# A change to a kernel

A Trainium2 kernel in raw Bass. Each change is traced through the code before it is run; then its result is given, and at the end why.

## The inputs

The reference program's inputs, by name, type and shape:

~~~text
x: float32 [4, 256, 256]
ctx_512: float32 [4, 256, 64]
g_xattn: float32 [1]
g_ffn: float32 [1]
L0_xattn_W0: float32 [8, 64, 32]
L0_xattn_a_self0: float32 [8, 32]
L0_xattn_a_neigh0: float32 [8, 32]
L0_xattn_b0: float32 [8, 32]
L0_xattn_W1: float32 [8, 256, 32]
L0_xattn_a_self1: float32 [8, 32]
L0_xattn_a_neigh1: float32 [8, 32]
L0_xattn_b1: float32 [8, 32]
L0_ffn_w_router: float32 [8, 256]
L0_ffn_wg: float32 [8, 640, 256]
L0_ffn_wu: float32 [8, 640, 256]
L0_ffn_wd: float32 [8, 256, 640]
L0_ffn_sg: float32 [2, 640, 256]
L0_ffn_su: float32 [2, 640, 256]
L0_ffn_sd: float32 [2, 256, 640]
~~~

## The kernel

This version passes the check below. Parts that the changes do not touch are left out, as marked.

~~~python
import itertools
from contextlib import ExitStack
import concourse.bass as bass
from concourse import mybir
F32 = mybir.dt.float32
BF16 = mybir.dt.bfloat16
U32 = mybir.dt.uint32
I32 = mybir.dt.int32
ALU = mybir.AluOpType
ACT = mybir.ActivationFunctionType
AX = mybir.AxisListType
P = 128
B, N, D = 4, 256, 256
F_IN = 64
HEADS, FO = 8, 32
E, NSH, I = 8, 2, 640
T = B * N
HV = N // P
TT = T // P
KC = D // P
IC = I // P
TOPK = 2
SLOT_TILES = TOPK * TT + E - 1
REGION = T + P
REGIONS = E + 1
ROW = D + 8
W_COL, ID_COL = D, D + 1
QUAD = 4
UNITS = HV * HEADS // QUAD
LAYERS = 2
LEAK = 0.2
MASK = 1e10
EPS = 1e-5
BIG = 3.0e38
GU = 2 * I
W_GU, W_DOWN = KC * GU, IC * D
W_EXP = W_GU + W_DOWN
SHARED_AT = E * W_EXP
SHARED_DOWN_AT = SHARED_AT + NSH * W_GU
GATE_CHUNKS = ((0, 256), (256, 256), (512, 128))
SIDES = 2
KINDS = 2
T_ROWS = KINDS * HEADS
T_AT, S_AT, WA_COLS = 0, T_ROWS, T_ROWS + HEADS
A_COLS = SIDES * HEADS
RAMPS = 17
BATCHES = 2
BT = TT // BATCHES
PIECES = NSH * IC
DOWNS = ((0, 0), (0, 1), (1, 0), (1, 1))
FILL_ORDER = tuple(range(PIECES + len(DOWNS)))
SLOTS_IN = 6
RING = 3
WEIGHTS_AHEAD = 2
PEELED = 4
ROUTED_LOOPS = (SLOT_TILES - WEIGHTS_AHEAD - PEELED) // SLOTS_IN
QUADS = HEADS // QUAD
ORDER = ((0, 0), (1, 0), (2, 0), (0, 1), (3, 0), (1, 1), (2, 1), (3, 1))
STREAM = len(ORDER)
ALL_UNITS = STREAM * UNITS
LAST = STREAM - 1
PAIR = 2
AHEAD = 4
def second_layer(L):
    return 0 <= L < STREAM and ORDER[L][1] == 1
def step_after(n, steps):
    return UNITS * (ORDER.index((n, 1)) + 1) + steps
TURN_X_NORM = {step_after(n, UNITS - 1): n for n in range(PAIR)}
COPY_X_NORM = {step_after(n, UNITS): n for n in range(PAIR)}
CHOOSE = {step_after(PAIR - 1, UNITS + 1 + k): k for k in range(TOPK)}
def routers_before(w):
    return sum(1 for at in COPY_X_NORM if at < w)
def layer_of(n, layer):
    return ORDER.index((n, layer))
def nodes_at(L):
    ready = UNITS * (L - 2) + 1
    if ORDER[L][1] == 1:
        ready = max(ready, UNITS * (layer_of(ORDER[L][0], 0) + 1) + 2)
    return ready
NODES_AT = {nodes_at(L): L for L in range(PAIR, STREAM)}
FIRST_FILL = step_after(0, UNITS)
SECOND_FILL = step_after(1, UNITS)
def filler_slots(w):
    if w < FIRST_FILL:
        return ()
    if w < SECOND_FILL:
        first = 2 * (w - FIRST_FILL) - 1
        return tuple((0, FILL_ORDER[s]) if 0 <= s < len(FILL_ORDER) else None for s in (first, first + 1))
    first = 2 * (w - SECOND_FILL) - 1
    return tuple((1, s) if s >= 0 else None for s in (first, first + 1))
FILLED = 2 * (ALL_UNITS - SECOND_FILL) - 1
def piece_bank(n, i):
    return (PIECES * (n - 1) + i) % 3 if n > 0 else i % 2
def gate_col(i):
    c0, cw = GATE_CHUNKS[i * P // 256]
    return 2 * c0 + i * P - c0, 2 * c0 + cw + i * P - c0
def build(nc, x, ctx_t, w0, w1, w0_t, w1_t, a_cols, gates, bias_t, w_router, w_routed, w_shared, t_rows, slots, out):
    with ExitStack() as stack:
        def sb(name, shape, dt=F32):
            return stack.enter_context(nc.sbuf_tensor(name, shape, dt))[(slice(None),) * len(shape)]
        def bank(name, shape, dt=F32):
            return stack.enter_context(nc.psum_tensor(name, shape, dt))[(slice(None),) * len(shape)]
        def sem(name):
            return stack.enter_context(nc.semaphore(name))
        weights = sb("weights", [P, (E + NSH) * W_EXP])
        ring = [weights[:, SHARED_AT + i * W_GU:SHARED_AT + (i + 1) * W_GU] for i in range(RING)]
        late_rows = [[sb(f"rows{n}{k}", [P, HV, ROW]) for k in range(TOPK)] for n in range(PAIR, B)]
# ... lines 108 to 111 left out
        tanh_gates = sb("tanh_gates", [P, 2])
        hidden = sb("hidden", [P, NSH * IC * N])
        hid_shared = hidden.rearrange("p (e i n) -> p e i n", e=NSH, i=IC)
        hid_t = hidden[:, 0:2 * I].rearrange("p (s i) -> p s i", s=2)
        gate_tanh = sb("gate_tanh", [P, 3, N])
        gate_silu = sb("gate_silu", [P, 3, N])
        y_sb = sb("y_sb", [P, HV, D])
        tile_in = sb("tile_in", [P, SLOTS_IN, ROW])
        tile_t = sb("tile_t", [P, 2, KC, P])
        w1_sb = sb("w1_sb", [P, KC, D])
        wa_sb = sb("wa_sb", [P, 1 + KC, WA_COLS])
        LATE = 7
        scratch_at = [(E - LATE) * W_EXP]
        def carve(shape, dt=F32):
            n = 1
            for s in shape[1:]:
                n *= s
            n = n if dt == F32 else (n + 1) // 2
            a = scratch_at[0]
            scratch_at[0] = a + n
            assert scratch_at[0] <= E * W_EXP
            v = weights[:, a:a + n]
            if dt != F32:
                v = v.bitcast(dt)
            if len(shape) == 3:
                v = v.rearrange("p (a b) -> p a b", a=shape[1])
            return v
        x_in = [carve([P, HV, D]) if n < PAIR else sb(f"x_in{n}", [P, HV, D]) for n in range(B)]
        spare_in = tile_in.rearrange("p s r -> p (s r)")
        spare_t = tile_t.rearrange("p s k n -> p (s k n)")
        mask = [carve([P, HV, D]) for n in range(PAIR)] + [
            spare_in[:, n * HV * D:(n + 1) * HV * D].rearrange("p (h d) -> p h d", h=HV) for n in range(B - PAIR)]
        ctx_sb = [carve([P, N]) for c in range(PAIR)]
        w0_sb = carve([P, D])
        w0_t_sb = carve([P, KC, F_IN])
        w1_t_sb = carve([P, KC, D])
        a_sb = carve([P, LAYERS * KC, A_COLS])
        gates_sb = carve([P, 2])
        t_wide = [carve([P, QUADS * KINDS, QUAD * N]) for c in range(PAIR)]
        t_few = [carve([P, N]) for c in range(PAIR)]
        s_cols = [carve([P, HV, HEADS]) for c in range(PAIR)]
        feat = [carve([P, HV, D]) for c in range(PAIR)]
        logits = carve([P, AHEAD, QUAD * N])
        probs_t = carve([P, 2, QUAD * HV * P])
        neg_max = carve([P, AHEAD, QUAD])
        sums = carve([P, PAIR, HV * HEADS])
        o_inv = carve([P, HV * HEADS])
        invb = carve([P, QUADS, N])
        bias = carve([P, 3, LAYERS * QUADS])
        stats = [carve([P, HV, 8]) for c in range(PAIR)]
        att = carve([P, QUADS, N])
        inv_wide = att.rearrange("p a (h f) -> p (a h) f", f=FO)
        elu = [carve([P, QUADS, N]) for c in range(PAIR)]
        h0_t = [carve([P, KC, N]) for n in range(PAIR)] + [
            v.rearrange("p (k n) -> p k n", k=KC) for v in (spare_in[:, 2 * HV * D:3 * HV * D], spare_t)]
        rows = [[carve([P, HV, ROW]) for k in range(TOPK)] for n in range(PAIR)] + late_rows
        def bias_col(kind, layer, quad):
            a = layer * QUADS + quad
            return bias[:, kind, a:a + 1]
        ps_c = bank("ps_c", [P, 2, 512])
        ps_pt = bank("ps_pt", [P, QUAD * HV * P])
        ps_y = ps_pt.rearrange("p (h c d) -> p h c d", h=HV, c=PAIR)
        ps_f = bank("ps_f", [P, 512])
        ps_t = bank("ps_t", [P, 512])
        ps_o = bank("ps_o", [P, 512])
# ... lines 177 to 184 left out
        ld_expert = [sem(f"ld_expert{e}") for e in range(E)]
# ... lines 186 to 198 left out
        bent_ready, max_ready = sem("bent_ready"), sem("max_ready")
        probs_ready, probs_turned = sem("probs_ready"), sem("probs_turned")
        probs_copied = sem("probs_copied")
        o_ready, o_read, exp_ready = sem("o_ready"), sem("o_read"), sem("exp_ready")
        sums_inverted, invb_turned, invb_copied = sem("sums_inverted"), sem("invb_turned"), sem("invb_copied")
        h0_ready, h1_ready, h1_turned, h1_read = sem("h0_ready"), sem("h1_ready"), sem("h1_turned"), sem("h1_read")
        ld_bias, bias_ready = sem("ld_bias"), sem("bias_ready")
        x_norm_ready, x_norm_turned, x_norm_copied = sem("x_norm_ready"), sem("x_norm_turned"), sem("x_norm_copied")
        rows_copied, router_ready, router_exped = sem("rows_copied"), sem("router_ready"), sem("router_exped")
        both_ready, ranks_ready, ranks_read = sem("both_ready"), sem("ranks_ready"), sem("ranks_read")
        sent_ready, st_early_rows, st_late_rows = sem("sent_ready"), sem("st_early_rows"), sem("st_late_rows")
        gu_ready, tanh_ready, silu_ready, hid_ready = sem("gu_ready"), sem("tanh_ready"), sem("silu_ready"), sem("hid_ready")
        y_ready, y_saved, st_base = sem("y_ready"), sem("y_saved"), sem("st_base")
        fill_step, st_fill, table_ready = sem("fill_step"), sem("st_fill"), sem("table_ready")
        r_gu, r_tanh, r_silu, r_hid = sem("r_gu"), sem("r_tanh"), sem("r_silu"), sem("r_hid")
        r_y, r_ysb = sem("r_y"), sem("r_ysb")
        r_ld = [sem(f"r_ld{i}") for i in range(SLOTS_IN)]
        r_xt, r_xtc, r_add = sem("r_xt"), sem("r_xtc"), sem("r_add")
        router_exp = sb("router_exp", [P, BT, E])
        score_r = sb("score_r", [P, BT, E])
        sel = sb("sel", [P, TOPK, BT * E])
        both_bf = sb("both_bf", [P, BT * E], BF16)
# ... lines 221 to 223 left out
        before = sb("before", [P, BT * E])
# ... lines 225 to 248 left out
        def _(sp):
            def load_ctx(n):
                sp.dma_start(ctx_sb[n % PAIR][0:F_IN, :], ctx_t[n]).then_inc(ld_ctx[n % PAIR], 16)
            def load_x(n):
                sp.dma_start(x_in[n], x[n * N:(n + 1) * N, :].rearrange("(h p) d -> p h d", p=P)).then_inc(ld_x[n], 16)
            sp.dma_start(a_sb, a_cols.rearrange("(c p) a -> p c a", p=P)).then_inc(ld_a, 16)
            load_x(0)
# ... lines 256 to 260 left out
            sp.dma_start(w1_sb, w1.rearrange("(k p) n -> p k n", p=P)).then_inc(ld_w1, 16)
            sp.dma_start(bias[:, 0, :], bias_t).then_inc(ld_bias, 16)
            sp.dma_start(router_w, w_router.rearrange("(k p) e -> p k e", p=P)).then_inc(ld_router, 16)
            for n in range(PAIR, B):
                load_x(n)
            def spread_rows(L):
                c = L % PAIR
                sp.wait_ge(t_copied, L)
                sp.dma_start(t_rows[L], t_few[c][0:T_ROWS, :]).then_inc(st_t, 16)
                if L >= PAIR:
                    sp.wait_ge(max_ready, UNITS * (L - 1))
                sp.wait_ge(st_t, 16 * L)
                for quad in range(QUADS):
                    half = KINDS * QUAD
                    src = t_rows[L, quad * half:(quad + 1) * half, :].rearrange("(o r) n -> o (r n)", o=1)
                    sp.dma_start(t_wide[c][:, quad * KINDS:(quad + 1) * KINDS, :].rearrange("p k n -> p (k n)"),
                                 src.to_broadcast([P, half * N])).then_inc(ld_t[c][quad], 16)
            sp.wait_ge(feat_ready, 1)
            load_ctx(2)
            spread_rows(1)
            sp.wait_ge(feat_ready, 2)
            load_ctx(3)
            spread_rows(2)
            sp.dma_start(weights[:, SHARED_AT:SHARED_AT + NSH * W_EXP], w_shared).then_inc(ld_shared, 16)
            spread_rows(3)
            sp.wait_ge(fill_step, 3)
            fill = pad_row.rearrange("p (o r) -> p o r", o=1).to_broadcast([P, REGION // P, ROW])
            sp.dma_start(slots[E * REGION:(E + 1) * REGION, :].rearrange("(k p) r -> p k r", p=P), fill).then_inc(st_fill, 16)
            sp.dma_start(out[T:T + P, :], zero_row).then_inc(st_fill, 16)
            for e in range(E - LATE):
                sp.dma_start(weights[:, e * W_EXP:(e + 1) * W_EXP], w_routed[e]).then_inc(ld_expert[e], 16)
            for L in range(4, STREAM):
                spread_rows(L)
            def load_tile(j, slot):
                row = sp.value_load(row_i[0:1, bass.ds(j, 1)], min_val=0, max_val=REGION * REGIONS - P)
                sp.dma_start(tile_in[:, slot, :], slots[bass.ds(row, P), :]).then_inc(r_ld[slot], 16)
            sp.wait_ge(x_norm_ready, HV * B)
            sp.wait_ge(y_saved, PAIR)
            sp.wait_ge(st_early_rows, 16 * TOPK * HV * PAIR)
            for e in range(E - LATE, E):
                sp.dma_start(weights[:, e * W_EXP:(e + 1) * W_EXP], w_routed[e]).then_inc(ld_expert[e], 16)
            sp.wait_ge(st_late_rows, 16 * TOPK * HV * (B - PAIR))
            sp.wait_ge(st_fill, 16 * 2)
            sp.wait_ge(st_pads, 16 * E)
            sp.wait_ge(table_ready, 1)
            for j in range(SLOTS_IN):
                load_tile(j, j)
            FULL = SLOT_TILES // SLOTS_IN - 1
            with sp.Fori(1, 1 + FULL) as q:
                for s in range(SLOTS_IN):
# ... lines 311 to 318 left out
        def _(pool):
# ... lines 320 to 338 left out
            for n in range(B):
                for k in range(TOPK):
                    pool.memset(rows[n][k][:, :, ID_COL + 1:ROW], 0.0).then_inc(ramp_ready, 1)
            def power(nth, c):
                if 0 < nth < B:
                    pool.wait_ge(squares_ready, nth)
                    pool.tensor_scalar(stats[c][:, :, 7:8], stats[c][:, :, 7:8], 1.0 / D, EPS, ALU.mult, ALU.add).then_inc(var_step, 1)
                    pool.wait_ge(var_step, nth)
                else:
                    pool.wait_ge(var_ready, 1 if nth == 0 else nth - B + 2)
                pool.tensor_tensor(stats[c][:, :, 7:8], stats[c][:, :, 7:8], minus_half.rearrange("p (a o) -> p a o", o=1),
                                   ALU.pow).then_inc(inv_ready, 1)
            def copy_rows(n):
                pool.wait_ge(x_norm_ready, HV * n + HV)
                pool.sem_inc(pool_passed, 1)
                pool.tensor_copy(rows[n][1][:, :, 0:D], rows[n][0][:, :, 0:D]).then_inc(rows_copied, 1)
            def send_rows(n):
                pool.wait_ge(sent_ready, n // PAIR + 1)
                pool.sem_inc(pool_passed, 1)
                for k in range(TOPK):
                    for half in range(HV):
                        pool.indirect_dma_start(
                            out=slots, out_offset=bass.IndirectOffsetOnAxis(ap=pos[:, n // PAIR, k, n % PAIR * HV + half:n % PAIR * HV + half + 1], axis=0),
                            in_=rows[n][k][:, half, :], in_offset=None).then_inc(st_early_rows if n < PAIR else st_late_rows, 16)
            def make_mask(n, c):
                pool.wait_ge(inv_ready, n + 1)
                for half in range(HV):
                    pool.tensor_scalar(mask[n][:, half, :], x_in[n][:, half, :], stats[c][:, half, 6:7], stats[c][:, half, 7:8],
                                       ALU.subtract, ALU.mult).then_inc(mask_step, 1)
                pool.wait_ge(mask_step, HV * (n + 1))
                pool.tensor_scalar(mask[n], mask[n], 1.0, MASK, ALU.subtract, ALU.mult).then_inc(mask_ready, 1)
# ... lines 370 to 374 left out
                copy_rows(n)
            for n in range(B):
                send_rows(n)
            pool.wait_ge(fill_step, 3)
            pool.wait_ge(pads_ready, 1)
            for e in range(E):
                pool.indirect_dma_start(out=slots, out_offset=bass.IndirectOffsetOnAxis(ap=pad_pos[:, e:e + 1], axis=0),
                                        in_=pad_row, in_offset=None).then_inc(st_pads, 16)
            pool.wait_ge(st_fill, 16 * 2)
            pool.wait_ge(st_base, 16 * B)
            def add_tile(j, slot, y_slot):
                pool.wait_ge(r_ysb, j + 1)
                pool.sem_inc(pool_passed, 1)
                pool.indirect_dma_start(
                    out=out, out_offset=bass.IndirectOffsetOnAxis(ap=tile_in[:, slot, ID_COL:ID_COL + 1].bitcast(U32), axis=0),
                    in_=y_sb[:, y_slot, :], in_offset=None, compute_op=ALU.add).then_inc(r_add, 16)
                pool.wait_ge(r_add, 16 * (j + 1))
            with pool.Fori(0, SLOT_TILES // SLOTS_IN) as q:
                for s in range(SLOTS_IN):
# ... lines 394 to 397 left out
        def _(pe):
            def feature_sources(L):
                n, layer = ORDER[L]
                if layer == 0:
                    v = ctx_sb[n % PAIR]
                    return [(v[0:F_IN, :], w0_sb[0:F_IN, :], wa_sb[0:F_IN, 0, :])]
                return [(h0_t[n][:, k, :], w1_sb[:, k, :], wa_sb[:, 1 + k, :]) for k in range(KC)]
            def sources_ready(L):
                n, layer = ORDER[L]
                if layer == 0:
                    pe.wait_ge(ld_ctx[n % PAIR], 16 * (n // PAIR + 1))
                else:
                    pe.wait_ge(wa_ready, 2)
                    pe.wait_ge(h0_ready, n + 1)
# ... lines 412 to 426 left out
            def sum_columns(layer):
                rows_in = F_IN if layer == 0 else P
                for k in range(1 if layer == 0 else KC):
                    for c in range(KC):
                        lhs = w0_t_sb[:, c, :] if layer == 0 else w1_t_sb[:, c, k * P:(k + 1) * P]
                        mm = pe.matmul(ps_t[0:rows_in, k * A_COLS:(k + 1) * A_COLS], lhs, a_sb[:, layer * KC + c, :],
                                       start=(c == 0), stop=(c == KC - 1))
                mm.then_inc(wa_summed, 1)
            def first_wide(quad):
                v, w, wa = feature_sources(0)[0]
                for i in range(QUAD):
                    a = T_AT + quad * KINDS * QUAD + i
                    mm = pe.matmul(ps_wide[quad][:, i * N:(i + 1) * N], wa[:, a:a + 1].to_broadcast([F_IN, P]), v, start=True, stop=True)
                mm.then_inc(wide_ready, 1)
# ... lines 441 to 453 left out
            def turn(w):
                pe.wait_ge(probs_ready, w + 1)
                if w == 0:
                    pe.wait_ge(wide_copied, QUADS)
                else:
                    pe.wait_ge(probs_copied, w)
                for i in range(QUAD * HV):
                    mm = pe.transpose(ps_pt[:, i * P:(i + 1) * P], logits[:, w % AHEAD, i * P:(i + 1) * P], ident)
                mm.then_inc(probs_turned, 1)
            def weigh(w):
                L, u = w // UNITS, w % UNITS
# ... lines 465 to 477 left out
                if u == UNITS - 1:
                    mm.then_inc(o_ready, 1)
            def turn_rows(src, done):
                for half in range(HV):
                    for k in range(KC):
                        mm = pe.transpose(ps_t[:, (k * HV + half) * P:(k * HV + half + 1) * P],
                                          src[:, half, k * P:(k + 1) * P], ident)
                mm.then_inc(done, 1)
            def spread_inverse(L):
                pe.wait_ge(sums_inverted, L + 1)
                pe.wait_ge(feat_copied, min(L + 2, STREAM))
                if L > 0:
                    pe.wait_ge(invb_copied, L)
                for quad in range(QUADS):
                    for half in range(HV):
                        a = half * HEADS + quad * QUAD
                        v = inv_wide[:, a:a + QUAD, :].rearrange("p h f -> p (h f)")
                        mm = pe.transpose(ps_f[:, quad * N + half * P:quad * N + (half + 1) * P], v, ident)
                mm.then_inc(invb_turned, 1)
            def turn_h1(L):
                n = ORDER[L][0]
                pe.wait_ge(h1_ready, n + 1)
                for half in range(HV):
                    for quad in range(QUADS):
                        mm = pe.transpose(ps_t[:, half * D + quad * P:half * D + (quad + 1) * P],
                                          elu[L % PAIR][:, quad, half * P:(half + 1) * P], ident)
                mm.then_inc(h1_turned, 1)
            def turn_x_norm(n):
                pe.wait_ge(x_norm_ready, HV * (n + 1))
                turn_rows(rows[n][0], x_norm_turned)
            def router(n, dst):
                pe.wait_ge(x_norm_copied, n + 1)
                for half in range(HV):
                    for k in range(KC):
                        mm = pe.matmul(dst[:, half * E:(half + 1) * E], x_norm_t[n % PAIR][:, k, half * P:(half + 1) * P],
                                       router_w[:, k, :], start=(k == 0), stop=(k == KC - 1))
                mm.then_inc(router_ready, 1)
            def ranks(b, dst):
                pe.wait_ge(both_ready, b + 1)
                tiles = [both_bf[:, t * E:(t + 1) * E] for t in range(BT)]
                for t in range(BT):
                    pe.matmul(dst[:, t * E:(t + 1) * E], below, tiles[t], start=True, stop=(t == 0))
                    for i in range(t):
                        pe.matmul(dst[:, t * E:(t + 1) * E], ones_bf, tiles[i], start=False, stop=(i == t - 1))
                for t in range(BT):
                    mm = pe.matmul(dst[:, BT * E:(BT + 1) * E], ones_bf, tiles[t], start=(t == 0), stop=(t == BT - 1))
                mm.then_inc(ranks_ready, 1)
            def gate_up(n, i, dst):
                base = SHARED_AT + i // IC * W_GU
                for part, col in enumerate(gate_col(i % IC)):
                    for k in range(KC):
                        a = base + k * GU + col
                        mm = pe.matmul(dst[:, part * N:(part + 1) * N], weights[:, a:a + P],
                                       x_norm_t[n % PAIR][:, k, :], start=(k == 0), stop=(k == KC - 1))
                mm.then_inc(gu_ready, 1)
            def down(n, half, e, dst):
                for i in range(IC):
                    a = SHARED_DOWN_AT + e * W_DOWN + i * D
                    mm = pe.matmul(dst, hid_shared[:, e, i, half * P:(half + 1) * P], weights[:, a:a + D],
                                   start=(e == 0 and i == 0), stop=(e == NSH - 1 and i == IC - 1))
                if half == HV - 1 and e == NSH - 1:
                    mm.then_inc(y_ready, 1)
            def shared_piece(n, i):
                m = PIECES * (n - 1) + i
                if i == 0:
                    pe.wait_ge(x_norm_copied, n + 1)
                if m == 2:
                    pe.wait_ge(y_saved, 1)
                if m >= 3:
                    pe.wait_ge(hid_ready, PIECES * n + i - 2)
                gate_up(n, i, ps_chunk[piece_bank(n, i)])
            def filler(slot):
# ... lines 550 to 560 left out
                else:
                    half, e = DOWNS[piece - PIECES]
                    if piece == PIECES:
                        pe.wait_ge(t_copied, STREAM - 1)
                        pe.wait_ge(s_copied, STREAM)
                    pe.wait_ge(hid_ready, PIECES * n + IC * (e + 1))
# ... lines 567 to 607 left out
            def shared_down(n, e, half):
                pe.wait_ge(hid_ready, PIECES * n + IC * (e + 1))
                if e == 0 and half == 0:
                    pe.wait_ge(probs_copied, ALL_UNITS)
                    if n > PAIR:
                        pe.wait_ge(y_saved, n - 1)
                down(n, half, e, ps_y[:, half, n % PAIR, :])
            weigh(ALL_UNITS - 1)
            turn_x_norm(2)
            shared_piece(1, FILLED)
            pe.wait_ge(invb_copied, STREAM)
            ranks(0, ps_f)
            shared_piece(1, FILLED + 1)
# ... lines 621 to 628 left out
            for i in range(PIECES):
# ... lines 630 to 633 left out
                if i == 4:
                    pe.wait_ge(o_read, STREAM)
                    ranks(1, ps_o)
                if i == 7:
# ... lines 638 to 643 left out
            def turn_in(q, r):
                j = SLOTS_IN * q + r
                pe.wait_ge(r_ld[r % SLOTS_IN], 16 * (q + r // SLOTS_IN + 1))
                if not isinstance(j, int) or j >= 1:
                    pe.wait_ge(r_xtc, j)
                for k in range(KC):
                    mm = pe.transpose(ps_t[:, k * P:(k + 1) * P], tile_in[:, r % SLOTS_IN, k * P:(k + 1) * P], ident)
                mm.then_inc(r_xt, 1)
# ... lines 652 to 666 left out
            def down_at(q, r):
                e = pe.value_load(expert_i[0:1, bass.ds(SLOTS_IN * q + r, 1)], min_val=0, max_val=E - 1)
                return e * W_EXP
            def down_tile(q, r):
                j = SLOTS_IN * q + r
                off = down_at(q, r)
                pe.wait_ge(r_hid, 3 * j + 2)
                if not isinstance(j, int) or j >= 1:
                    pe.wait_ge(r_ysb, j)
                for i in range(IC):
                    if i == IC - 1:
                        pe.wait_ge(r_hid, 3 * j + 3)
                    mm = pe.matmul(ps_o[:, 0:D], hid_t[:, r % 2, i * P:(i + 1) * P],
                                   weights[:, bass.ds(off + (W_GU + i * D), D)], start=(i == 0), stop=(i == IC - 1))
                mm.then_inc(r_y, 1)
            def step(q, r):
                s = SLOTS_IN * q + r
                inner = not isinstance(s, int)
                if inner or s < SLOT_TILES:
                    gate_chunk(q, r, 0)
                if inner or s + 1 < SLOT_TILES:
                    turn_in(q, r + 1)
                if inner or s >= 1:
                    down_tile(q, r - 1)
                if inner or s < SLOT_TILES:
                    gate_chunk(q, r, 1)
                    gate_chunk(q, r, 2)
# ... lines 694 to 699 left out
            step(0, 0)
            pe.wait_ge(y_saved, B)
            for s in range(1, PEELED):
                step(0, s)
# ... lines 704 to 709 left out
        def _(act):
            act.dma_start(w0_t_sb, w0_t.rearrange("(k p) n -> p k n", p=P)).then_inc(ld_w0_t, 16)
            act.dma_start(ctx_sb[0][0:F_IN, :], ctx_t[0]).then_inc(ld_ctx[0], 16)
            act.wait_ge(ld_gates, 16)
            act.activation(tanh_gates, gates_sb, ACT.Tanh).then_inc(gates_ready, 1)
            def copy_features(L):
                act.wait_ge(feat_ready, L + 1)
                if L >= PAIR:
                    act.wait_ge(o_ready, L - PAIR + 1)
                act.activation(feat[L % PAIR].rearrange("p a d -> p (a d)"), ps_f, ACT.Copy).then_inc(feat_copied, 1)
            def mask_stats(n):
                c = n % PAIR
                act.wait_ge(ld_x[n], 16)
                if n >= PAIR:
                    act.wait_ge(mask_ready, n - PAIR + 1)
                for half in range(HV):
                    act.activation(hidden[:, half * D:(half + 1) * D], x_in[n][:, half, :], ACT.Copy,
                                   accum_out=stats[c][:, half, 4:5]).then_inc(moment_step, 1)
                act.wait_ge(moment_step, 2 * HV * (n - 1) + HV)
                act.activation(stats[c][:, :, 6:7], stats[c][:, :, 4:5], ACT.Copy, scale=1.0 / D).then_inc(moment_step, 1)
                act.activation(stats[c][:, :, 5:6], stats[c][:, :, 4:5], ACT.Copy, scale=-1.0 / D).then_inc(moment_step, 1)
                act.wait_ge(moment_step, 2 * HV * n)
                for half in range(HV):
                    ins = act.activation(hidden[:, half * D:(half + 1) * D], x_in[n][:, half, :], ACT.Square,
                                         bias=stats[c][:, half, 5:6], accum_out=stats[c][:, half, 7:8])
                ins.then_inc(squares_ready, 1)
            def copy_first_wide(quad):
                act.wait_ge(wide_ready, quad + 1)
                act.activation(t_wide[0][:, KINDS * quad, :], ps_wide[quad], ACT.Copy)
                act.activation(t_wide[0][:, KINDS * quad + 1, :], ps_wide[quad], ACT.Copy, scale=LEAK).then_inc(wide_copied, 1)
            def copy_nodes(L):
                act.wait_ge(nodes_ready, L + 1)
                if L >= PAIR:
                    act.wait_ge(max_ready, UNITS * (L - 1))
                act.activation(s_cols[L % PAIR].rearrange("p a h -> p (a h)"), ps_n[:, N:N + HV * HEADS], ACT.Copy).then_inc(s_copied, 1)
                if L > PAIR:
                    act.wait_ge(st_t, 16 * (L - PAIR))
                if L > 0:
                    act.activation(t_few[L % PAIR][0:T_ROWS, :], ps_n[0:T_ROWS, 0:N], ACT.Copy).then_inc(t_copied, 1)
            def exponent(w):
                L, u = w // UNITS, w % UNITS
                act.wait_ge(max_ready, w + 1)
                for i in range(QUAD):
                    v = logits[:, w % AHEAD, i * N:(i + 1) * N]
                    s = u * QUAD + i
                    ins = act.activation(v, v, ACT.Exp, bias=neg_max[:, w % AHEAD, i:i + 1], scale=-1.0,
                                         accum_out=sums[:, L % PAIR, s:s + 1])
                ins.then_inc(probs_ready, 1)
            def copy_turned(w):
                act.wait_ge(probs_turned, w + 1)
                act.activation(probs_t[:, w % 2, :], ps_pt, ACT.Copy).then_inc(probs_copied, 1)
            def copy_inverse(L):
                act.wait_ge(invb_turned, L + 1)
                if L > 0:
                    act.wait_ge(o_read, L)
                act.activation(invb.rearrange("p a n -> p (a n)"), ps_f, ACT.Copy).then_inc(invb_copied, 1)
            def elu_exponent(L):
                act.wait_ge(o_read, L + 1)
                for quad in range(QUADS):
                    ins = act.activation(att_exp[:, quad, :], att[:, quad, :], ACT.Exp, bias=bias_col(0, ORDER[L][1], quad))
                ins.then_inc(exp_ready, 1)
            def copy_x_norm(n):
                act.wait_ge(x_norm_turned, n + 1)
                act.activation(x_norm_t[n % PAIR].rearrange("p k n -> p (k n)"), ps_t, ACT.Copy).then_inc(x_norm_copied, 1)
            def router_exponent(n, src):
                act.wait_ge(router_ready, n + 1)
                if n >= PAIR:
                    act.wait_ge(both_ready, 1)
                act.activation(router_exp[:, n % PAIR * HV:n % PAIR * HV + HV, :], src[:, 0:HV * E].rearrange("p (a e) -> p a e", a=HV),
                               ACT.Exp, scale=-1.0).then_inc(router_exped, 1)
            def tanh_piece(n, i, s):
                act.wait_ge(gu_ready, PIECES * n + i + 1)
                act.activation(gate_tanh[:, s, :], ps_chunk[s][:, 0:N], ACT.Tanh, scale=0.5).then_inc(tanh_ready, 1)
            def store_base(n):
                act.wait_ge(y_saved, n + 1)
                act.dma_start(out[n * N:(n + 1) * N, :].rearrange("(h p) d -> p h d", p=P), y_sb).then_inc(st_base, 16)
            mask_stats(1)
            copy_first_wide(0)
            copy_nodes(0)
            copy_first_wide(1)
            copy_nodes(1)
            copy_features(0)
            exponent(0)
            copy_features(1)
            for w in range(ALL_UNITS):
# ... lines 795 to 821 left out
            def shared_tanh(n, i):
                tanh_piece(n, i, piece_bank(n, i))
# ... lines 824 to 839 left out
            def tanh_chunk(s, c):
                cw = GATE_CHUNKS[c][1]
                act.wait_ge(r_gu, 3 * s + c + 1)
                act.activation(gate_tanh[:, c, 0:cw], ps_chunk[c][:, 0:cw], ACT.Tanh, scale=0.5).then_inc(r_tanh, 1)
            def fill_ring(q, r):
                e = act.value_load(expert_i[0:1, bass.ds(SLOTS_IN * q + r, 1)], min_val=0, max_val=E - 1)
                act.activation(ring[r % RING], weights[:, bass.ds(e * W_EXP, W_GU)], ACT.Copy).then_inc(ring_filled, 1)
            def copy_in(q, r):
                act.wait_ge(r_xt, SLOTS_IN * q + r + 1)
                act.activation(tile_t[:, r % 2, :, :].rearrange("p a b -> p (a b)"), ps_t[:, 0:D], ACT.Copy).then_inc(r_xtc, 1)
            def step(q, r):
                s = SLOTS_IN * q + r
                inner = not isinstance(s, int)
                if inner or s < SLOT_TILES:
                    tanh_chunk(s, 0)
                if inner or s + 1 < SLOT_TILES:
                    copy_in(q, r + 1)
                if inner or s + WEIGHTS_AHEAD < SLOT_TILES:
                    fill_ring(q, r + WEIGHTS_AHEAD)
                if inner or s < SLOT_TILES:
                    tanh_chunk(s, 1)
                    tanh_chunk(s, 2)
            for e in range(E):
                act.wait_ge(ld_expert[e], 16)
            act.wait_ge(table_ready, 1)
            fill_ring(0, 0)
# ... lines 866 to 877 left out
        def _(dve):
            count = [0]
            def link(ins):
                count[0] += 1
                ins.then_inc(dstep, 1)
                dve.wait_ge(dstep, count[0])
            def weigh_columns(layer):
                dve.wait_ge(wa_summed, layer + 1)
                if layer == 0:
                    wa, sums_a = wa_sb[0:F_IN, 0:1, :], ps_t[0:F_IN, 0:A_COLS].rearrange("p (k a) -> p k a", k=1)
                else:
                    wa, sums_a = wa_sb[:, 1:1 + KC, :], ps_t[:, 0:KC * A_COLS].rearrange("p (k a) -> p k a", k=KC)
                both = wa[:, :, T_AT:T_AT + T_ROWS].rearrange("p k (q d i) -> p k q d i", q=QUADS, d=KINDS)
                neigh = sums_a[:, :, 0:HEADS].rearrange("p k (q i) -> p k q i", q=QUADS)
                dve.tensor_copy(both[:, :, :, 0, :], neigh)
                dve.tensor_scalar(both[:, :, :, 1, :], neigh, LEAK, None, ALU.mult)
                dve.tensor_scalar(wa[:, :, S_AT:S_AT + HEADS], sums_a[:, :, HEADS:A_COLS], 1.0 - LEAK, None, ALU.mult
                                  ).then_inc(wa_ready, 1)
            def row_stats(src, c, nth):
                for half in range(HV):
                    dve.bn_stats(stats[c][:, half, 0:6], src[:, half, :]).then_inc(bn_ready, 1)
                dve.wait_ge(bn_ready, HV * nth)
                for half in range(HV):
                    ins = dve.bn_aggr(stats[c][:, half, 6:8], stats[c][:, half, 0:6])
                link(ins)
                dve.tensor_scalar(stats[c][:, :, 7:8], stats[c][:, :, 7:8], EPS, None, ALU.add).then_inc(var_ready, 1)
            def first_mask_stats():
                dve.wait_ge(ld_x[0], 16)
                row_stats(x_in[0], 0, 1)
            def bend(w):
                L, u = w // UNITS, w % UNITS
                half, quad, c = u // 2, u % 2, L % PAIR
                if w >= AHEAD:
                    dve.wait_ge(probs_turned, w - AHEAD + 1)
                if u == 0:
                    dve.wait_ge(s_copied, L + 1)
                if L == 0:
                    dve.wait_ge(wide_copied, quad + 1)
                else:
                    dve.wait_ge(ld_t[c][quad], 16 * ((L + 1) // PAIR if c else L // PAIR))
                for i in range(QUAD):
                    h = quad * QUAD + i
# ... lines 920 to 924 left out
            def mask_max(w):
                L, u = w // UNITS, w % UNITS
                n, layer = ORDER[L]
                if u == 0 and layer == 0:
                    dve.wait_ge(mask_ready, n + 1)
                dve.wait_ge(bent_ready, w + 1)
                for i in range(QUAD):
                    v = logits[:, w % AHEAD, i * N:(i + 1) * N]
                    ins = dve.tensor_tensor_reduce(v, v, mask[n][:, u // 2, :], -1.0, BIG, ALU.add, ALU.min,
                                                   neg_max[:, w % AHEAD, i:i + 1])
                ins.then_inc(max_ready, 1)
            def invert_sums(L):
                dve.wait_ge(probs_ready, UNITS * (L + 1))
                link(dve.reciprocal(o_inv, sums[:, L % PAIR, :]))
                dve.tensor_copy(inv_wide, o_inv.rearrange("p (h o) -> p h o", o=1).to_broadcast([P, HV * HEADS, FO])
                                ).then_inc(sums_inverted, 1)
            def divide(L):
                c = L % PAIR
                dve.wait_ge(o_ready, L + 1)
                dve.wait_ge(invb_copied, L + 1)
                dve.tensor_tensor(att, ps_o.rearrange("p (a n) -> p a n", a=QUADS), invb, ALU.mult).then_inc(o_read, 1)
                dve.wait_ge(o_read, L + 1)
                for quad in range(QUADS):
                    ins = dve.tensor_scalar(elu[c][:, quad, :], att[:, quad, :], bias_col(1, ORDER[L][1], quad),
                                            bias_col(2, ORDER[L][1], quad), ALU.max, ALU.add)
                link(ins)
            def end_elu(L):
                n, layer = ORDER[L]
                c = L % PAIR
                dve.wait_ge(exp_ready, L + 1)
                dst, done = (h0_t[n], h0_ready) if layer == 0 else (elu[c], h1_ready)
                dve.scalar_tensor_tensor(out=dst, in0=att_exp, scalar=1.0, in1=elu[c], op0=ALU.min, op1=ALU.add).then_inc(done, 1)
            def add_attention(n):
                dve.wait_ge(h1_turned, n + 1)
                dve.scalar_tensor_tensor(out=x_in[n], in0=ps_t.rearrange("p (h d) -> p h d", h=HV), scalar=tanh_gates[:, 0:1],
                                         in1=x_in[n], op0=ALU.mult, op1=ALU.add).then_inc(h1_read, 1)
                dve.wait_ge(h1_read, n + 1)
                row_stats(x_in[n], n % PAIR, n + 2)
            def normalise(n):
                c = n % PAIR
                dve.wait_ge(inv_ready, B + n + 1)
                for half in range(HV):
                    dve.tensor_scalar(rows[n][0][:, half, 0:D], x_in[n][:, half, :], stats[c][:, half, 6:7], stats[c][:, half, 7:8],
                                      ALU.subtract, ALU.mult).then_inc(x_norm_ready, 1)
            def silu_up(n, ready_tanh, ready_silu, ready_hid, s, w, gate, up, dst):
                dve.wait_ge(ready_tanh, n + 1)
                dve.scalar_tensor_tensor(out=gate_silu[:, s, 0:w], in0=gate_tanh[:, s, 0:w], scalar=1.0, in1=gate,
                                         op0=ALU.add, op1=ALU.mult).then_inc(ready_silu, 1)
                dve.wait_ge(ready_silu, n + 1)
                dve.scalar_tensor_tensor(out=dst, in0=gate_silu[:, s, 0:w], scalar=0.5, in1=up,
                                         op0=ALU.mult, op1=ALU.mult).then_inc(ready_hid, 1)
            def shared_piece(n, i, s):
                silu_up(PIECES * n + i, tanh_ready, silu_ready, hid_ready, s, N, ps_chunk[s][:, 0:N],
                        ps_chunk[s][:, N:2 * N], hid_shared[:, i // IC, i % IC, :])
            def save_base(n, src):
                dve.wait_ge(y_ready, n + 1)
                if n > 0:
                    dve.wait_ge(st_base, 16 * n)
                dve.scalar_tensor_tensor(out=y_sb, in0=src, scalar=tanh_gates[:, 1:2], in1=x_in[n],
                                         op0=ALU.mult, op1=ALU.add).then_inc(y_saved, 1)
            def over_experts(ap):
                return ap.rearrange("p (t o) -> p t o", o=1).to_broadcast([P, BT, E])
            def over_tiles(ap, n=BT):
                return ap.rearrange("p (o e) -> p o e", o=1).to_broadcast([P, n, E])
            def te(ap):
                return ap.rearrange("p (t e) -> p t e", e=E)
            def choose(b, k):
                if k == 0:
# ... lines 993 to 1003 left out
                else:
                    dve.tensor_tensor(both_bf, sel[:, 0, :], sel[:, 1, :], ALU.add).then_inc(both_ready, 1)
            def place(b, src):
                link(dve.tensor_tensor(top_r, best[:, 0, :], best[:, 1, :], ALU.add))
                link(dve.reciprocal(top_r, top_r))
                dve.wait_ge(ranks_ready, b + 1)
                link(dve.tensor_tensor(te(before), te(src[:, 0:BT * E]), over_tiles(next_row), ALU.add))
                dve.tensor_tensor(next_row, next_row, src[:, BT * E:(BT + 1) * E], ALU.add).then_inc(ranks_read, 1)
                dve.wait_ge(ranks_read, b + 1)
                dve.wait_ge(rows_copied, PAIR * (b + 1))
# ... lines 1014 to 1048 left out
            def filled_piece(slot):
                if slot and slot[1] < PIECES:
                    shared_piece(*slot, piece_bank(*slot))
            def tail_piece(n, i):
                shared_piece(n, i, piece_bank(n, i))
# ... lines 1054 to 1115 left out
            def hidden_chunk(q, r, c):
                c0, cw = GATE_CHUNKS[c]
                silu_up(3 * (SLOTS_IN * q + r) + c, r_tanh, r_silu, r_hid, c, cw, ps_chunk[c][:, 0:cw],
                        ps_chunk[c][:, cw:2 * cw], hid_t[:, r % 2, c0:c0 + cw])
            def scale_output(q, r):
                j = SLOTS_IN * q + r
                dve.wait_ge(r_y, j + 1)
                if not isinstance(j, int) or j >= 2:
                    dve.wait_ge(r_add, 16 * (j - 1))
                dve.tensor_scalar(y_sb[:, r % 2, :], ps_o[:, 0:D], tile_in[:, r % SLOTS_IN, W_COL:W_COL + 1], None, ALU.mult
                                  ).then_inc(r_ysb, 1)
            def step(q, r):
                s = SLOTS_IN * q + r
                inner = not isinstance(s, int)
                if inner or s < SLOT_TILES:
                    hidden_chunk(q, r, 0)
                if inner or s >= 1:
                    scale_output(q, r - 1)
                if inner or s < SLOT_TILES:
                    hidden_chunk(q, r, 1)
                    hidden_chunk(q, r, 2)
            step(0, 0)
            dve.wait_ge(st_base, 16 * B)
            for s in range(1, PEELED):
                step(0, s)
            with dve.Fori(0, ROUTED_LOOPS) as q:
                for r in range(PEELED, PEELED + SLOTS_IN):
                    step(q, r)
            for s in range(PEELED + SLOTS_IN * ROUTED_LOOPS, SLOT_TILES + 1):
                step(0, s)
def kernel(x, ctx_512, g_xattn, g_ffn, L0_xattn_W0, L0_xattn_a_self0, L0_xattn_a_neigh0, L0_xattn_b0,
           L0_xattn_W1, L0_xattn_a_self1, L0_xattn_a_neigh1, L0_xattn_b1, L0_ffn_w_router, L0_ffn_wg,
# ... lines 1148 to 1152 left out
    def gate_up_rows(gate, up):
        n = gate.shape[0]
        g = np.asarray(gate).transpose(0, 2, 1).reshape(n, KC, P, I)
        u = np.asarray(up).transpose(0, 2, 1).reshape(n, KC, P, I)
        cols = []
        for c0, cw in GATE_CHUNKS:
            cols += [g[..., c0:c0 + cw], u[..., c0:c0 + cw]]
        return np.concatenate(cols, -1)
    def down_rows(down):
        n = down.shape[0]
        return np.asarray(down).transpose(0, 2, 1).reshape(n, IC, P, D).transpose(0, 2, 1, 3).reshape(n, P, W_DOWN)
    def all_rows(gate, up, down):
        n = gate.shape[0]
        return [gate_up_rows(gate, up).transpose(0, 2, 1, 3).reshape(n, P, W_GU), down_rows(down)]
    def by_head(*sides):
        cols = np.zeros((HEADS, FO, len(sides), HEADS), np.float32)
        for i, a in enumerate(sides):
            for h in range(HEADS):
                cols[h, :, i, h] = np.asarray(a)[h]
        return cols.reshape(HEADS * FO, len(sides) * HEADS)
# ... lines 1173 to 1188 left out
    args = {n: nc.dram_tensor(n, a.shape, mybir.dt.from_np(a.dtype), kind="ExternalInput").ap()
            for n, a in arrays.items()}
    args["t_rows"] = nc.dram_tensor("t_rows", (STREAM, T_ROWS, N), mybir.dt.float32, kind="Internal").ap()
    args["slots"] = nc.dram_tensor("slots", (REGIONS * REGION, ROW), mybir.dt.float32, kind="Internal").ap()
    args["out"] = nc.dram_tensor("out", (T + P, D), mybir.dt.float32, kind="ExternalOutput").ap()
# ... lines 1194 to 1197 left out
~~~

## The check

Each version is built for the chip and then run in the instruction-level simulator with its race detector on. The run must end, and the outputs must be finite and agree with the reference within bounds. A version can fail by a data race, a semaphore race, a deadlock, NaN or inf, wrong values, a read of memory that it has not written, or a refusal by the build. The simulator fills memory that was never written with NaN and refuses most reads of bytes that still belong to an earlier tile.

## Change 1, to the kernel above

~~~diff
--- before.py
+++ after.py
@@ -120,23 +120,22 @@
         tile_t = sb("tile_t", [P, 2, KC, P])
         w1_sb = sb("w1_sb", [P, KC, D])
         wa_sb = sb("wa_sb", [P, 1 + KC, WA_COLS])
-        LATE = 7
-        scratch_at = [(E - LATE) * W_EXP]
-        def carve(shape, dt=F32):
+        FIRST_SCRATCH, FIRST_TAIL = 1, 6
+        scratch_at = {"attention": FIRST_SCRATCH * W_EXP, "tail": FIRST_TAIL * W_EXP}
+        scratch_end = {"attention": FIRST_TAIL * W_EXP, "tail": E * W_EXP}
+        def carve(shape, until="attention"):
             n = 1
             for s in shape[1:]:
                 n *= s
-            n = n if dt == F32 else (n + 1) // 2
-            a = scratch_at[0]
-            scratch_at[0] = a + n
-            assert scratch_at[0] <= E * W_EXP
+            a = scratch_at[until]
+            scratch_at[until] = a + n
+            assert scratch_at[until] <= scratch_end[until]
             v = weights[:, a:a + n]
-            if dt != F32:
-                v = v.bitcast(dt)
             if len(shape) == 3:
                 v = v.rearrange("p (a b) -> p a b", a=shape[1])
             return v
-        x_in = [carve([P, HV, D]) if n < PAIR else sb(f"x_in{n}", [P, HV, D]) for n in range(B)]
+        x_in = [carve([P, HV, D], until="tail") if n < PAIR else sb(f"x_in{n}", [P, HV, D]) for n in range(B)]
+        base_sum = [y_sb if n < PAIR else x_in[n] for n in range(B)]
         spare_in = tile_in.rearrange("p s r -> p (s r)")
         spare_t = tile_t.rearrange("p s k n -> p (s k n)")
         mask = [carve([P, HV, D]) for n in range(PAIR)] + [
@@ -154,17 +153,17 @@
         logits = carve([P, AHEAD, QUAD * N])
         probs_t = carve([P, 2, QUAD * HV * P])
         neg_max = carve([P, AHEAD, QUAD])
-        sums = carve([P, PAIR, HV * HEADS])
-        o_inv = carve([P, HV * HEADS])
-        invb = carve([P, QUADS, N])
-        bias = carve([P, 3, LAYERS * QUADS])
-        stats = [carve([P, HV, 8]) for c in range(PAIR)]
-        att = carve([P, QUADS, N])
+        sums = carve([P, PAIR, HV * HEADS], until="tail")
+        o_inv = carve([P, HV * HEADS], until="tail")
+        invb = carve([P, QUADS, N], until="tail")
+        bias = carve([P, 3, LAYERS * QUADS], until="tail")
+        stats = [carve([P, HV, 8], until="tail") for c in range(PAIR)]
+        att = carve([P, QUADS, N], until="tail")
         inv_wide = att.rearrange("p a (h f) -> p (a h) f", f=FO)
-        elu = [carve([P, QUADS, N]) for c in range(PAIR)]
-        h0_t = [carve([P, KC, N]) for n in range(PAIR)] + [
+        elu = [carve([P, QUADS, N], until="tail") for c in range(PAIR)]
+        h0_t = [carve([P, KC, N], until="tail") for n in range(PAIR)] + [
             v.rearrange("p (k n) -> p k n", k=KC) for v in (spare_in[:, 2 * HV * D:3 * HV * D], spare_t)]
-        rows = [[carve([P, HV, ROW]) for k in range(TOPK)] for n in range(PAIR)] + late_rows
+        rows = [[carve([P, HV, ROW], until="tail") for k in range(TOPK)] for n in range(PAIR)] + late_rows
         def bias_col(kind, layer, quad):
             a = layer * QUADS + quad
             return bias[:, kind, a:a + 1]
@@ -287,18 +286,24 @@
             fill = pad_row.rearrange("p (o r) -> p o r", o=1).to_broadcast([P, REGION // P, ROW])
             sp.dma_start(slots[E * REGION:(E + 1) * REGION, :].rearrange("(k p) r -> p k r", p=P), fill).then_inc(st_fill, 16)
             sp.dma_start(out[T:T + P, :], zero_row).then_inc(st_fill, 16)
-            for e in range(E - LATE):
+            for e in range(FIRST_SCRATCH):
                 sp.dma_start(weights[:, e * W_EXP:(e + 1) * W_EXP], w_routed[e]).then_inc(ld_expert[e], 16)
             for L in range(4, STREAM):
                 spread_rows(L)
             def load_tile(j, slot):
                 row = sp.value_load(row_i[0:1, bass.ds(j, 1)], min_val=0, max_val=REGION * REGIONS - P)
                 sp.dma_start(tile_in[:, slot, :], slots[bass.ds(row, P), :]).then_inc(r_ld[slot], 16)
+            def load_experts(first, last):
+                for e in range(first, last):
+                    sp.dma_start(weights[:, e * W_EXP:(e + 1) * W_EXP], w_routed[e]).then_inc(ld_expert[e], 16)
+            sp.wait_ge(max_ready, ALL_UNITS)
+            sp.wait_ge(probs_turned, ALL_UNITS)
+            sp.wait_ge(o_ready, STREAM)
+            load_experts(FIRST_SCRATCH, FIRST_TAIL)
             sp.wait_ge(x_norm_ready, HV * B)
             sp.wait_ge(y_saved, PAIR)
             sp.wait_ge(st_early_rows, 16 * TOPK * HV * PAIR)
-            for e in range(E - LATE, E):
-                sp.dma_start(weights[:, e * W_EXP:(e + 1) * W_EXP], w_routed[e]).then_inc(ld_expert[e], 16)
+            load_experts(FIRST_TAIL, E)
             sp.wait_ge(st_late_rows, 16 * TOPK * HV * (B - PAIR))
             sp.wait_ge(st_fill, 16 * 2)
             sp.wait_ge(st_pads, 16 * E)
@@ -782,7 +787,7 @@
                 act.activation(gate_tanh[:, s, :], ps_chunk[s][:, 0:N], ACT.Tanh, scale=0.5).then_inc(tanh_ready, 1)
             def store_base(n):
                 act.wait_ge(y_saved, n + 1)
-                act.dma_start(out[n * N:(n + 1) * N, :].rearrange("(h p) d -> p h d", p=P), y_sb).then_inc(st_base, 16)
+                act.dma_start(out[n * N:(n + 1) * N, :].rearrange("(h p) d -> p h d", p=P), base_sum[n]).then_inc(st_base, 16)
             mask_stats(1)
             copy_first_wide(0)
             copy_nodes(0)
@@ -978,9 +983,9 @@
                         ps_chunk[s][:, N:2 * N], hid_shared[:, i // IC, i % IC, :])
             def save_base(n, src):
                 dve.wait_ge(y_ready, n + 1)
-                if n > 0:
-                    dve.wait_ge(st_base, 16 * n)
-                dve.scalar_tensor_tensor(out=y_sb, in0=src, scalar=tanh_gates[:, 1:2], in1=x_in[n],
+                if n == 1:
+                    dve.wait_ge(st_base, 16)
+                dve.scalar_tensor_tensor(out=base_sum[n], in0=src, scalar=tanh_gates[:, 1:2], in1=x_in[n],
                                          op0=ALU.mult, op1=ALU.add).then_inc(y_saved, 1)
             def over_experts(ap):
                 return ap.rearrange("p (t o) -> p t o", o=1).to_broadcast([P, BT, E])
@@ -1135,7 +1140,7 @@
                     hidden_chunk(q, r, 1)
                     hidden_chunk(q, r, 2)
             step(0, 0)
-            dve.wait_ge(st_base, 16 * B)
+            dve.wait_ge(st_base, 16 * PAIR)
             for s in range(1, PEELED):
                 step(0, s)
             with dve.Fori(0, ROUTED_LOOPS) as q:
~~~

### Trace

1. Hunks in diff order.
 - Hunk 1: `LATE` and one cursor become two areas of `weights`, attention (experts 1 to 5) and tail (experts 6 and 7). The dtype option of `carve` goes. `x_in[0..1]` go to tail. `base_sum` is `y_sb` for n = 0, 1 and `x_in[n]` for n = 2, 3.
 - Hunk 2: `sums`, `o_inv`, `invb`, `bias`, `stats`, `att`, `elu`, `h0_t[0..1]`, `rows[0..1]` go to tail.
 - Hunk 3: SP loads expert 0 early. Experts 1 to 5 load after `max_ready`, `probs_turned` and `o_ready`. Experts 6 and 7 load after the old three waits.
 - Hunk 4: `store_base` reads `base_sum[n]`.
 - Hunk 5: `save_base` writes `base_sum[n]` and waits on `st_base` only for n = 1.
 - Hunk 6: after `step(0, 0)` the DVE waits `st_base` for 16 * PAIR = 32, not 64.

2. Do the areas hold? W_EXP = 2*1280 + 5*256 = 3840 floats. Attention has 5 * 3840 = 19200. Its uses are: mask 1024, ctx_sb 512, w0_sb 256, w0_t_sb 128, w1_t_sb 512, a_sb 64, gates_sb 2, t_wide 8192, t_few 512, s_cols 32, feat 1024, logits 4096, probs_t 2048, neg_max 16. Together they make 18418, leaving 782 floats. Tail has 7680. Its uses are: x_in 1024, sums 32, o_inv 16, invb 512, bias 12, stats 32, att 512, elu 1024, h0_t 1024, rows 2112. Together they make 6300. Both asserts hold. All printed calls pass float32 shapes, so dropping `bitcast` changes nothing there.

3. Can the load of experts 1 to 5 overwrite a live attention buffer? UNITS = 4, STREAM = 8, ALL_UNITS = 32.
 - `mask` is read by `mask_max`, whose last instruction increments `max_ready`; `max_ready >= 32` covers it.
 - `t_wide` and `s_cols` feed `bend`, partly left out. `mask_max` waits `bent_ready, w + 1`, so the printed chain puts bend 31 before `max_ready` 32.
 - `neg_max` is read by `exponent`, which gives `probs_ready`; `turn(w)` waits `probs_ready, w + 1`, so `probs_turned >= 32` covers it and the last reads of `logits`.
 - `probs_t` and `feat` are read by `weigh`. `o_ready` counts once per layer at u = 3, so 8 means the last weigh. TensorE matmuls complete in program order, so the earlier reads of `ctx_sb`, `w0_sb` and `a_sb` on that engine are behind it too.
 - `t_few` is read by the SP's own DMA, and `spread_rows(7)` already has `sp.wait_ge(st_t, 16 * L)` with 112.
 - `gates_sb` is read by an early ScalarE instruction that precedes every exponent in a strict FIFO.
 
 The definition of `att_exp` is left out. Its location is not assumed; no printed line puts it in the attention area.

4. Do the new SP waits form a cycle? Before them SP has issued `spread_rows(7)`, the last load attention needs. `max_ready`, `probs_turned` and `o_ready` then depend on DVE, ACT, PE and Pool only. The experts being loaded are consumed behind `act.wait_ge(ld_expert[e], 16)`, after the shared work. No printed producer of the three waits on `ld_expert`. No cycle.

5. Does anything in tail lose its cover? `x_in[0]` and `x_in[1]` are last read by `save_base(0)` and `save_base(1)`, and `sp.wait_ge(y_saved, PAIR)` follows both. Rows of the first pair are sent under `st_early_rows`, awaited at 16*2*2*2 = 128, all their DMAs. `h0_t`, `elu`, `att` and `stats` lie before `x_norm_ready >= 8`, which the last `normalise` gives. The second load keeps all three waits, so the tail is covered.

6. Is the in-place form of `save_base(2)` legal? Output and in1 are `x_in[2]`, same shape and order; in0 is PSUM, the only PSUM tensor input. `add_attention` uses the same elementwise aliasing, and each position is read before its result exists. The destination is SBUF float32. `normalise(2)` reads `x_in[2]` before on the same engine, and the row it produces feeds the shared pieces behind `y_ready`, so that read is finished. Nothing printed writes `x_in[2]` or `x_in[3]` afterwards, so their stores read stable data.

7. Next, `st_base` by value. `store_base(n)` waits `y_saved, n + 1` and its DMA adds 16. At n = 0, the DVE writes `y_sb`, y_saved = 1 and store 0 is issued. At n = 1, the DVE waits `st_base >= 16`. Store 1 cannot be issued before y_saved = 2, which comes from this very instruction, so only store 0 can give the 16. That wait is exact, and `y_sb` is free to overwrite.

8. At n = 2, `if n == 1` is false, so there is no `st_base` wait. The DVE waits `y_ready >= 3`, writes `x_in[2]`, and y_saved becomes 3. Store 2 is then allowed. Must store 1 have landed? ACT's only printed condition is `act.wait_ge(y_saved, n + 1)`. PE's `shared_down` waits only on `hid_ready`, `probs_copied` and `y_saved`. No printed line waits for `st_base` 32 between them. At n = 3 the same holds for store 3. Stores 1, 2 and 3 can be in flight together on one semaphore.

9. Does the shared ACT queue order their completions? The Trainium skill's DMA page on bandwidth and descriptors says completion is not FIFO per issuing engine: the up to 16 DMA engines each post their own increment, and two DMAs in flight on one semaphore can satisfy a wait between them. So issue order gives nothing here.

10. The DVE then runs `step(0, 0)`, which does hidden chunks only, and reaches `dve.wait_ge(st_base, 16 * PAIR)`. The value 32 is meant as stores 0 and 1. It can also be 16 from store 0 plus 16 from store 2, or 16 plus a mixture of increments of stores 1, 2 and 3. In the old code `save_base(n)` waited 16 * n before allowing the next store, and the final wait was the full 64, so every value named one set of DMAs. Here 32 does not.

11. What does that expose? `step(0, 1)` calls `scale_output(0, 0)`, which writes `y_sb[:, 0, :]`. Store 1 reads `y_sb` whole. If store 2 supplied some of the counts, that write is unordered with store 1's read, and out rows of n = 1 can take routed values. The ambiguous wait stands in front of that write, so the semaphore fault is met before the data fault. Other partial waits on DMA counts, such as `st_t` in `spread_rows`, are serialised: each DMA is waited for before the next on that semaphore. They do not share this flaw.

12. The remaining `st_base` wait is the Pool's `16 * B` = 64, the total of all four stores, so it is exact. `r_add` and the routed loops are untouched.

13. Weighing: the area split, the early expert load and the in-place sums close on printed lines. The removed waits at n = 2 and n = 3 leave three DMAs able to raise `st_base` while the DVE waits for 32. The expected first report is a semaphore race on `st_base`. A data race on `y_sb` between store 1 and `scale_output` is its consequence and the second candidate.

Verdict before the run: it fails with a semaphore race (chance of passing: 6 in 100).

### Result

The version failed with a semaphore race.

~~~text
SemaphoreRace: DVE (I-5222) waits for semaphore $188 st_base >= 32, which can be met by Activation (I-3791) (incremented it to 32) and also by Activation (I-3900) (incremented it to 64): on hardware the wait may pass after either.
~~~

## Trying a fix

Steps 8 and 10 found it: `st_base >= 32` is the DVE's `16 * PAIR` wait. I-3791's 32 fits store 1, I-3900's 64 store 3. The first pair needs its own count; a second semaphore supplies it and keeps late stores out of that wait.

~~~diff
--- before.py
+++ after.py
@@ -209,4 +209,5 @@
         gu_ready, tanh_ready, silu_ready, hid_ready = sem("gu_ready"), sem("tanh_ready"), sem("silu_ready"), sem("hid_ready")
         y_ready, y_saved, st_base = sem("y_ready"), sem("y_saved"), sem("st_base")
+        st_late_base = sem("st_late_base")
         fill_step, st_fill, table_ready = sem("fill_step"), sem("st_fill"), sem("table_ready")
         r_gu, r_tanh, r_silu, r_hid = sem("r_gu"), sem("r_tanh"), sem("r_silu"), sem("r_hid")
@@ -387,5 +388,6 @@
                                         in_=pad_row, in_offset=None).then_inc(st_pads, 16)
             pool.wait_ge(st_fill, 16 * 2)
-            pool.wait_ge(st_base, 16 * B)
+            pool.wait_ge(st_base, 16 * PAIR)
+            pool.wait_ge(st_late_base, 16 * (B - PAIR))
             def add_tile(j, slot, y_slot):
                 pool.wait_ge(r_ysb, j + 1)
@@ -788,5 +790,6 @@
             def store_base(n):
                 act.wait_ge(y_saved, n + 1)
-                act.dma_start(out[n * N:(n + 1) * N, :].rearrange("(h p) d -> p h d", p=P), base_sum[n]).then_inc(st_base, 16)
+                act.dma_start(out[n * N:(n + 1) * N, :].rearrange("(h p) d -> p h d", p=P), base_sum[n]).then_inc(
+                    st_base if n < PAIR else st_late_base, 16)
             mask_stats(1)
             copy_first_wide(0)
~~~

`st_base` now ends at 32, from stores 0 and 1 alone, so the DVE's wait names both reads of `y_sb`. The Pool waits for 32 on each semaphore, the full totals, before it adds to `out`. The risks are a left-out wait on `st_base` for more than 32, which would deadlock, the semaphore budget, and a hidden race over the early expert loads, as `att_exp` is not printed. A pass is likely. Chance of passing: 84 in 100.

The patched version passed the check.

The run confirms the split: `st_base` at 32 now means that stores 0 and 1 have landed, and the Pool's two waits cover all four stores. No left-out wait on `st_base` stopped the run, and the semaphores sufficed. The patch cures the fault and adds no order between stores, so their overlap, the area split and the early expert load stay, at the price of one semaphore. The patched version was not run on a chip.

## Why change 1 failed

The deciding rule comes from the Trainium skill's page "DMA: Bandwidth & Descriptors": DMAs in flight on one semaphore can fill each other's count, and completion is not FIFO per issuing engine. A wait for part of the total then names no particular DMA when a later DMA on that semaphore can supply the count before the intended one has landed.

In the first kernel, `if n > 0: dve.wait_ge(st_base, 16 * n)` let each store go only after the previous one had landed, and the DVE waited for the full total.

On a chip, `scale_output` could overwrite `y_sb` while store 1 still reads it, giving wrong rows of `out`; not run.

The trace in hindsight. The forecast was right. Step 8 decided it, with steps 9 and 10, and they hold. The area sums recount to 18418 of 19200 and 6300 of 7680 floats. Step 11's second fault, the unordered write of `y_sb` against store 1, is closed in the patched version by the same split. Step 3 rested partly on left-out lines for `bend` and `att_exp`. The patched version keeps the area split and the early expert load, so the check found no fault in them.

To carry over. When a change removes the waits that kept DMAs on one semaphore apart, or lowers a wait from the full total to a part of it, check whether a later DMA on that semaphore can supply the count before the intended one has landed.
